# A change to a kernel

A Trainium2 kernel in Tile for eight cores. Each change is traced through the code before it is run; then its result is given, and at the end why.

## The inputs

From the reference program:

~~~python
kernel_name = 'mk_prb_d1_jaxref_r8_bf7ebf'
~~~

The reference program's inputs, by name, type and shape, before any split over the cores:

~~~text
L0_attn_x: bfloat16 [2, 1024, 256]
L0_attn_norm_w: bfloat16 [256]
L0_attn_norm_b: bfloat16 [256]
L0_attn_x_proj_w: bfloat16 [256, 256]
L0_attn_dt_proj_w: bfloat16 [256, 128]
L0_attn_dt_proj_b: bfloat16 [256]
L0_attn_A_log: bfloat16 [256, 64]
L0_attn_D_param: bfloat16 [256]
L0_attn_out_proj_w: bfloat16 [256, 256]
L0_ffn_gate_w: bfloat16 [64, 256]
L0_ffn_gate_bias: bfloat16 [64]
L0_ffn_w_up_shared: bfloat16 [256, 512]
L0_ffn_w_down_shared: bfloat16 [512, 256]
L0_ffn_w1_experts: bfloat16 [64, 256, 128]
L0_ffn_w2_experts: bfloat16 [64, 128, 256]
~~~

## The kernel

This version passes the check below.

~~~python
import ml_dtypes
import numpy as np
import concourse.bass as bass
from concourse import mybir
dt = mybir.dt
ALU = mybir.AluOpType
AF = mybir.ActivationFunctionType
BF = dt.bfloat16
F32 = dt.float32
QUARTER = ("core_b", "hbm")
def input_shard_spec():
    return {
        "L0_attn_x": ("core_a", None, None),
        "L0_attn_dt_proj_w": (QUARTER, None),
        "L0_attn_dt_proj_b": (QUARTER,),
        "L0_attn_A_log": (QUARTER, None),
    }
def kernel(tc, ins, outs):
    with tc.manual_schedule():
        _body(tc, ins, outs)
def _body(tc, ins, outs):
    nc = tc.nc
    V, S, G, T, SY = nc.vector, nc.scalar, nc.gpsimd, nc.tensor, nc.sync
    ins = {n: t[tuple(slice(None) for _ in t.shape)] for n, t in ins.items()}
    out = outs[0][:, :, :]
    NJ, GJ = 32, 8
    J = [2 * i for i in range(8)] + [2 * i + 1 for i in range(8)] + [16 + 2 * i for i in range(8)]
    J += [16 + i for i in (1, 5, 9, 13, 3, 11, 7, 15)]
    CH = [(0, 2), (8, 2), (1, 2), (9, 2), (16, 2), (24, 2), (17, 4), (19, 4)]
    NH = 8
    DB = 6
    EPS = 1e-5
    scr_u = nc.dram_tensor("scr_u", [64, 1024], BF)[:, :]
    scr_w = nc.dram_tensor("scr_w", [64, 256], BF)[:, :]
    eye = nc.inline_tensor(np.eye(256).astype(ml_dtypes.bfloat16), name="eye256")[:, :]
    halves = nc.inline_tensor(np.kron(np.eye(2), np.ones((64, 1))).astype(np.float32), name="halves")[:, :]
    with tc.sbuf_pool(name="c", bufs=1) as P, tc.psum_pool(name="ps", bufs=1) as PS:
        def tl(name, shape, d=F32, **kw):
            return P.tile(shape, d, name=name, **kw)
        def bank(shape, d=F32, tag="hp"):
            return PS.tile(shape, d, name=tag, bufs=2 if tag == "hp" else 1)
        def two_banks():
            return PS.tile([128, 1024], F32, name="dtp", bufs=2)
        xs = tl("xs", [128, 10, 256], BF)
        x_in = ins["L0_attn_x"]
        def load_x(t0, t1):
            SY.dma_start(out=xs[:, t0:t1, :], in_=x_in[0, t0 * 128 : t1 * 128, :].rearrange("(t p) d -> p t d", p=128))
        load_x(0, 2)
        load_x(2, 4)
        xpw = tl("xpw", [128, 2, 256], BF)
        S.dma_start(out=xpw[:], in_=ins["L0_attn_x_proj_w"].rearrange("(a p) d -> p a d", p=128))
        S.preload_act_table_set("natural_log_exp_and_others")
        dtw = tl("dtw", [64, 128], BF)
        SY.dma_start(out=dtw[:], in_=ins["L0_attn_dt_proj_w"])
        vec = tl("vec", [128, 3, 2], BF)
        for i, nm in enumerate(("L0_attn_norm_w", "L0_attn_norm_b")):
            S.dma_start(out=vec[:, i, :], in_=ins[nm].rearrange("(p k) -> p k", k=2))
        alog = tl("alog", [64, 64], BF)
        S.dma_start(out=alog[:], in_=ins["L0_attn_A_log"])
        dtbr = tl("dtbr", [1, 64], BF)
        S.dma_start(out=dtbr[:], in_=ins["L0_attn_dt_proj_b"].unsqueeze(0))
        load_x(4, 8)
        pid = SY.partition_id()
        q = pid % 4
        seq = tl("seq", [128, 2, 64], BF)
        SY.dma_start(out=seq[:], in_=eye[:, bass.ds(q * 64, 64)].rearrange("(p k) m -> p k m", k=2))
        mine = tl("mine", [128, 1])
        SY.dma_start(out=mine[:], in_=halves[:, bass.ds(pid // 4, 1)])
        SY.dma_start(out=xs[:, 8:10, :],
                     in_=x_in[0, bass.ds(q * 256, 256), :].rearrange("(t p) d -> p t d", p=128))
        ones = tl("ones", [128, 128], BF)
        G.memset(ones[:], 1.0)
        ident = tl("ident", [128, 128], BF)
        G.affine_select(out=ident[:], in_=ones[:], pattern=[[-1, 128]], compare_op=ALU.is_equal,
                        fill=0.0, base=0, channel_multiplier=1)
        wps = PS.tile([128, 128], F32, name="hp", bufs=2)
        def dummies(n):
            for i in range(n):
                T.matmul(wps[:], lhsT=ones[:], rhs=ones[:], start=True, stop=True)
        dummies(30)
        lneps = tl("lneps", [128, 3])
        G.memset(lneps[:, 2:3], 1e-37)
        G.memset(lneps[:, 0:1], EPS * EPS)
        G.memset(lneps[:, 1:2], EPS)
        ident2 = tl("ident2", [128, 64], BF)
        G.tensor_add(out=ident2[:], in0=ident[:, 0:64], in1=ident[:, 64:128])
        sel = tl("sel", [128, 32, 2, 64], BF)
        for dh in range(2):
            G.tensor_copy(out=sel[:, :, dh, :],
                          in_=ident2[:, dh * 32 : dh * 32 + 32].unsqueeze(2).to_broadcast([128, 32, 64]))
        vecf = tl("vecf", [128, 3, 2])
        G.tensor_copy(out=vecf[:, 0:2], in_=vec[:, 0:2])
        alogd = tl("alogd", [64, 2, 64], BF)
        G.tensor_copy(out=alogd[:], in_=alog[:].unsqueeze(1).to_broadcast([64, 2, 64]))
        st = tl("st", [128, 10, 6])
        mv = tl("mv", [128, 10, 2])
        rr = tl("rr", [128, 8])
        r1 = tl("r1", [128, 2])
        Brep = tl("Brep", [128, 1024], BF)
        dth = tl("dth", [128, 2, 256], BF)
        uT = tl("uT", [128, 2, 256], BF)
        xhat = tl("ub", [128, 8, 256], BF, bufs=3)
        xnT = tl("wbc", [128, 2, 1024], BF, bufs=2)
        dtwT = tl("dtwT", [128, 64], BF)
        GT = tl("GT", [128, 2, 64], BF)
        xpB = tl("xpB", [128, 2, 2, 64], BF)
        xpC = tl("xpC", [128, 2, 2, 64], BF)
        Asc = tl("Asc", [128, 32])
        def bn(*ts):
            for t in ts:
                V.bn_stats(out=st[:, t, :], in_=xs[:, t, :])
        def aggr(*ts):
            for t in ts:
                V.bn_aggr(out=mv[:, t, :], in_=st[:, t, :])
        def rstd(t0, t1):
            rh = rr[:, t0:t1]
            S.activation(rh, mv[:, t0:t1, 1], AF.Ln, scale=1.0 + EPS, bias=lneps[:, 0:1])
            S.activation(rh, rh, AF.Exp, scale=-0.5)
        def normal(t, E=V):
            E.tensor_scalar(out=xhat[:, t, :], in0=xs[:, t, :], scalar1=mv[:, t, 0:1], scalar2=rr[:, t : t + 1],
                            op0=ALU.subtract, op1=ALU.mult)
        def xpose(h, c, k, ps):
            for t in range(2):
                T.transpose(ps[:, t * 128 : (t + 1) * 128], xhat[:, h * 4 + c * 2 + t, k::2], ident[:])
        def xn(on_act, h, c, k, ps):
            o = xnT[:, k, h * 512 + c * 256 : h * 512 + c * 256 + 256]
            if on_act:
                S.activation(o, ps, AF.Identity, scale=vecf[:, 0, k : k + 1], bias=vecf[:, 1, k : k + 1])
            else:
                V.tensor_scalar(out=o, in0=ps, scalar1=vecf[:, 0, k : k + 1], scalar2=vecf[:, 1, k : k + 1],
                                op0=ALU.mult, op1=ALU.add)
        def halves_mm(tag, w, h, row=None):
            ps = bank([128, 256], tag=tag)
            for hb in range(2):
                if row is not None:
                    T.matmul(ps[hb * 64 : hb * 64 + 64, :], lhsT=row, rhs=ones[0:1, :].unsqueeze(1).to_broadcast([1, 2, 128]),
                             start=True, stop=False)
            for hb in range(2):
                c0 = h * 512 + hb * 256
                for k in range(2):
                    T.matmul(ps[hb * 64 : hb * 64 + 64, :], lhsT=w[:, k, :], rhs=xnT[:, k, c0 : c0 + 256],
                             start=k == 0 and row is None, stop=k == 1)
            return ps
        zcs = {}
        def sp_abs(h, zps):
            zc = zcs[h] = tl("zc", [128, 256], F32, bufs=2)
            S.activation(zc[:], zps[:], AF.Abs)
        def sp_act(h):
            zc = zcs[h]
            S.activation(zc[:], zc[:], AF.Exp, scale=-1.0)
            S.activation(zc[:], zc[:], AF.Ln, bias=1.0)
        def sp_max(h, zps):
            V.scalar_tensor_tensor(out=dth[:, h, :], in0=zps[:], scalar=0.0, in1=zcs[h][:], op0=ALU.max, op1=ALU.add)
        def make_u(h, xqp):
            V.tensor_mul(out=uT[:, h, :], in0=xqp[:], in1=dth[:, h, :])
            for hb in range(2):
                store_u(h, hb, SY)
        def store_u(h, hb, E):
            c0 = h * 512 + hb * 256
            E.dma_start(out=scr_u[:, c0 : c0 + 256], in_=uT[hb * 64 : hb * 64 + 64, h, :])
        def b_mm(h):
            bps = bank([128, 512])
            for k in range(2):
                T.matmul(bps[:], lhsT=xpB[:, k].rearrange("p a b -> p (a b)"), rhs=xnT[:, k, h * 512 : h * 512 + 512],
                         start=k == 0, stop=k == 1)
            return bps
        def b_act(h, bps):
            S.activation(Brep[:, h * 512 : h * 512 + 512], bps[:], AF.Copy)
        ubs = {}
        def new_u(c):
            ubs[c] = tl("ub", [128, 4, 1024], BF, bufs=3)
        def load_u(c, sl=slice(0, 1024), i0=0, i1=4, dhs=(0, 1)):
            n, d0 = sl.stop - sl.start, CH[c][0] + i0 * CH[c][1]
            for dh in dhs:
                SY.dma_start(out=ubs[c][dh * 64 : dh * 64 + 64, i0:i1, sl],
                             in_=scr_u[dh * 32 + d0 : dh * 32 + CH[c][0] + (i1 - 1) * CH[c][1] + 1 : CH[c][1], sl]
                             .unsqueeze(0).to_broadcast([64, i1 - i0, n]))
        def load_tile_u(t, sl):
            for dh in range(2):
                SY.dma_start(out=u_of(t)[dh * 64 : dh * 64 + 64, sl],
                             in_=scr_u[dh * 32 + J[t], sl].unsqueeze(0).to_broadcast([64, sl.stop - sl.start]))
        def u_of(t):
            return ubs[t // 4][:, (J[t] - CH[t // 4][0]) // CH[t // 4][1]]
        def spread(ps, src, j, h):
            n = 512 if h is None else 256
            for hb in range(2):
                rhs = src[hb * 64 : hb * 64 + 64].rearrange("p h t -> p (h t)") if h is None else src[hb * 64 : hb * 64 + 64, h, :]
                T.matmul(ps[:, hb * 512 : hb * 512 + n],
                         lhsT=sel[hb * 64 : hb * 64 + 64, J[j]].rearrange("p a b -> p (a b)"),
                         rhs=rhs, start=True, stop=True)
        dAs, dbs, pu = {}, {}, {}
        def half_front(j, h, on_pe):
            ps = two_banks()
            spread(ps, dth, j, h)
            if on_pe:
                pu[j, h] = two_banks()
                spread(pu[j, h], uT, j, h)
            dA = dAs[j, h] = tl("dA", [128, 1024], F32, bufs=4)
            S.activation(dA[:, 0:512].rearrange("p (b t) -> p b t", b=2),
                         ps[:].rearrange("p (b t) -> p b t", b=2)[:, :, 0:256], AF.Exp, scale=Asc[:, J[j] : J[j] + 1])
        def half_db(j, h, on_dve=False):
            db = dbs[j, h] = tl("dbx", [128, 1024], BF, bufs=DB)
            sl = slice(h * 512, h * 512 + 512)
            if (j, h) in pu:
                V.tensor_mul(out=db[:, 0:512].rearrange("p (b t) -> p b t", b=2),
                             in0=pu[j, h][:].rearrange("p (b t) -> p b t", b=2)[:, :, 0:256],
                             in1=Brep[:, sl].rearrange("p (b t) -> p b t", b=2))
            else:
                (V if on_dve else G).tensor_mul(out=db[:, 0:512], in0=u_of(j)[:, sl], in1=Brep[:, sl])
        def half_scan(j, h, hg):
            V.tensor_tensor_scan(out=hg[:, j % GJ, h * 512 : h * 512 + 512], data0=dAs[j, h][:, 0:512],
                                 data1=dbs[j, h][:, 0:512], initial=hg[:, j % GJ, 511:512] if h else 0.0,
                                 op0=ALU.mult, op1=ALU.add)
        def front(j):
            ps = two_banks()
            spread(ps, dth, j, None)
            dA = dAs[j] = tl("dA", [128, 1024], F32, bufs=4)
            S.activation(dA[:].rearrange("p (h b t) -> p h b t", h=2, b=2),
                         ps[:].rearrange("p (b h t) -> p h b t", h=2, b=2), AF.Exp, scale=Asc[:, J[j] : J[j] + 1])
            db = dbs[j] = tl("dbx", [128, 1024], BF, bufs=DB)
            G.tensor_mul(out=db[:], in0=u_of(j), in1=Brep[:])
        def scan(j, hg):
            V.tensor_tensor_scan(out=hg[:, j % GJ, :], data0=dAs[j][:], data1=dbs[j][:], initial=0.0,
                                 op0=ALU.mult, op1=ALU.add)
        ps = bank([128, 64], BF, tag="yp")
        T.transpose(ps[:], dtw[:], ident[0:64, 0:64])
        dummies(9)
        bn(0, 1)
        aggr(0, 1)
        rstd(0, 2)
        S.activation(dtwT[:], ps[:], AF.Copy)
        gps = bank([128, 2, 64], tag="acc")
        for k in range(2):
            T.matmul(gps[:, k, :], lhsT=xpw[:, 0, k::2], rhs=dtwT[:], start=True, stop=True)
        pbc = bank([128, 2, 128], BF, tag="yp")
        for k in range(2):
            T.transpose(pbc[:, k, :], xpw[:, 1, k::2], ident[:])
        bn(2, 3)
        aggr(2, 3)
        normal(0)
        normal(1)
        rstd(2, 4)
        normal(2)
        normal(3)
        S.activation(GT[:], gps[:], AF.Copy)
        S.activation(xpB[:], pbc[:, :, 0:64].unsqueeze(2).to_broadcast([128, 2, 2, 64]), AF.Copy)
        xps = [[bank([128, 256], BF) for k in range(2)], [two_banks()[:].bitcast(BF)[:, 0:256] for k in range(2)]]
        for c in range(2):
            for k in range(2):
                xpose(0, c, k, xps[c][k])
        for c in range(2):
            for k in range(2):
                xn(k == 0, 0, c, k, xps[c][k][:, :])
        bn(4, 5, 6, 7)
        aggr(4, 5, 6, 7)
        S.activation(xpC[:], pbc[:, :, 64:128].unsqueeze(2).to_broadcast([128, 2, 2, 64]), AF.Copy)
        zps0 = halves_mm("acc", GT, 0, dtbr[:])
        aps = bank([128, 64])
        T.matmul(aps[:], lhsT=alogd[:].rearrange("p a b -> p (a b)"), rhs=ident[0:64, 0:64], start=True, stop=True)
        sp_abs(0, zps0)
        S.activation(Asc[0:64, :], aps[0:64, 0:32], AF.Exp)
        S.activation(Asc[64:128, :], aps[64:128, 32:64], AF.Exp)
        G.tensor_scalar_mul(out=Asc[:], in0=Asc[:], scalar1=-1.0)
        sp_act(0)
        rstd(4, 8)
        xqp0 = halves_mm("yp", seq, 0)
        bps0 = b_mm(0)
        b_act(0, bps0)
        sp_max(0, zps0)
        w1s, w2s, wbs = {}, {}, {}
        ROOTED = (5,)
        def load_wbc(c, parts=1):
            w = wbs[c] = tl("wbc", [128, 16, 256], BF, bufs=2)
            n = 16 // parts
            es = [e for e in range(0, 16, n) if c * 4 + e // 4 + 1 not in ROOTED or n > 4]
            for e in es:
                SY.dma_start(out=w[:, e : e + n],
                             in_=scr_w[c * 16 + e : c * 16 + e + n, :].unsqueeze(0).to_broadcast([128, n, 256]))
        def load_w1(c, e0=0, e1=8):
            if e0 == 0:
                w1s[c] = tl("w1", [128, 8, 256], BF, bufs=4)
            SY.dma_start(out=w1s[c][:, e0:e1],
                         in_=ins["L0_ffn_w1_experts"][c * 8 + e0 : c * 8 + e1].rearrange("e (p k) i -> p e (k i)", k=2))
        def load_w2(c, e0=0, e1=8):
            if e0 == 0:
                w2s[c] = tl("w2", [128, 8, 256], BF, bufs=4)
            SY.dma_start(out=w2s[c][:, e0:e1],
                         in_=ins["L0_ffn_w2_experts"][c * 8 + e0 : c * 8 + e1].rearrange("e p d -> p e d"))
        def load_experts(c):
            load_w1(c)
            load_w2(c)
        gw = tl("gw", [64, 256], BF)
        SY.dma_start(out=gw[:], in_=ins["L0_ffn_gate_w"])
        gb = tl("gb", [128, 64], BF)
        SY.dma_start(out=gb[:], in_=ins["L0_ffn_gate_bias"].unsqueeze(0).to_broadcast([128, 64]))
        wo = tl("wo", [128, 2, 256], BF)
        SY.dma_start(out=wo[:], in_=ins["L0_attn_out_proj_w"].rearrange("(a p) d -> p a d", p=128))
        SY.dma_start(out=vec[:, 2, :], in_=ins["L0_attn_D_param"].rearrange("(p k) -> p k", k=2))
        load_w1(0)
        make_u(0, xqp0)
        wup = tl("wup", [128, 2, 512], BF)
        wdn = tl("wdn", [128, 4, 256], BF)
        mvo = tl("mvo", [128, 2, 2])
        SY.dma_start(out=mvo[:], in_=mv[:, bass.ds(q * 2, 2), :])
        for c in range(2):
            new_u(c)
        nmr = tl("nmr", [128, 2])
        identf = tl("identf", [128, 128], F32)
        G.tensor_copy(out=identf[:], in_=ident[:])
        Wc = tl("Wc", [128, 4, 512], BF)
        G.memset(Wc[:].bitcast(F32), 0.0)
        xn1T = tl("xn1T", [128, 2, 256], BF)
        xn1 = tl("xn1", [128, 2, 256], F32)
        xn1Tf = tl("xn1Tf", [128, 2, 256], F32)
        gwT = tl("gwT", [128, 2, 64], F32)
        sc = tl("scb", [128, 2, 64], F32, bufs=2)
        sb = tl("scb", [128, 2, 64], F32, bufs=2)
        rw = tl("rw", [128, 2, 64], BF)
        def router_s():
            S.activation(r1[:], mvo[:, :, 1], AF.Ln, bias=lneps[:, 1:2])
            S.activation(r1[:], r1[:], AF.Exp, scale=-0.5)
            G.tensor_mul(out=nmr[:], in0=mvo[:, :, 0], in1=r1[:])
            G.tensor_scalar_mul(out=nmr[:], in0=nmr[:], scalar1=-1.0)
        def router_a():
            for t in range(2):
                S.activation(xn1[:, t, :], xs[:, 8 + t, :], AF.Identity, scale=r1[:, t : t + 1], bias=nmr[:, t : t + 1])
        def router_b():
            ps = bank([128, 128], BF)
            for k in range(2):
                T.transpose(ps[:, k * 64 : (k + 1) * 64], gw[:, k::2], ident[0:64, 0:64])
            S.activation(gwT[:].rearrange("p a b -> p (a b)"), ps[:], AF.Copy)
            for k in range(2):
                ps = bank([128, 256])
                for t in range(2):
                    T.transpose(ps[:, t * 128 : (t + 1) * 128], xn1[:, t, k::2], identf[:])
                S.activation(xn1Tf[:, k, :], ps[:], AF.Copy)
            G.tensor_copy(out=xn1T[:], in_=xn1Tf[:])
        def router_l():
            lps = bank([128, 2, 64])
            for t in range(2):
                for k in range(2):
                    T.matmul(lps[:, t, :], lhsT=xn1Tf[:, k, t * 128 : (t + 1) * 128], rhs=gwT[:, k, :],
                             start=k == 0, stop=k == 1)
            S.activation(sc[:], lps[:], AF.Exp, scale=-1.0)
            S.activation(sc[:], sc[:], AF.Ln, bias=1.0)
            S.activation(sc[:], sc[:], AF.Exp, scale=-1.0)
        def router_c():
            m8 = tl("gwT", [128, 16, 8], F32)
            V.tensor_add(out=sb[:], in0=sc[:], in1=gb[:].unsqueeze(1).to_broadcast([128, 2, 64]))
            yield
            for t in range(2):
                for g in range(8):
                    V.max(out=m8[:, t * 8 + g, :], in_=sb[:, t, g * 8 : g * 8 + 8])
                yield
            gs = tl("gs", [128, 2, 8], F32)
            V.tensor_add(out=gs[:].rearrange("p a b -> p (a b)"), in0=m8[:, :, 0], in1=m8[:, :, 1])
            yield
            g8 = tl("g8", [128, 2, 8], F32)
            t8 = tl("t8", [128, 2, 8], F32)
            mk = tl("mk", [128, 2, 8], F32)
            ms = tl("identf", [128, 2, 64], F32)
            for t in range(2):
                V.max(out=g8[:, t, :], in_=gs[:, t, :])
            yield
            V.tensor_tensor(out=mk[:], in0=gs[:], in1=g8[:, :, 3:4].to_broadcast([128, 2, 8]), op=ALU.is_lt)
            yield
            V.scalar_tensor_tensor(out=ms[:].rearrange("p t (a b) -> p (t a) b", b=8),
                                   in0=mk[:].rearrange("p t a -> p (t a)").unsqueeze(2).to_broadcast([128, 16, 8]),
                                   scalar=-1e30, in1=sb[:].rearrange("p t (a b) -> p (t a) b", b=8),
                                   op0=ALU.mult, op1=ALU.add)
            yield
            for t in range(2):
                V.max(out=t8[:, t, :], in_=ms[:, t, :])
            yield
            sm = tl("ssum", [128, 2], F32)
            for t in range(2):
                V.scalar_tensor_tensor(out=ms[:, t, :], in0=ms[:, t, :], scalar=t8[:, t, 5:6], in1=sc[:, t, :],
                                       op0=ALU.is_ge, op1=ALU.mult, accum_out=sm[:, t : t + 1])
            yield
            V.tensor_scalar_add(out=sm[:], in0=sm[:], scalar1=1e-20)
            yield
            V.reciprocal(out=sm[:], in_=sm[:])
            yield
            V.scalar_tensor_tensor(out=rw[:], in0=ms[:], scalar=2.5, in1=sm[:].unsqueeze(2).to_broadcast([128, 2, 64]),
                                   op0=ALU.mult, op1=ALU.mult)
            yield
        def router_d(sqw):
            wps = bank([64, 256], BF)
            for t in range(2):
                T.transpose(wps[:, t * 128 : (t + 1) * 128], rw[:, t, :], ident[:])
            wT = tl("wT", [64, 256], BF)
            S.activation(wT[:], wps[:], AF.Copy)
            S.activation(sqw[:], rw[:], AF.Ln, bias=lneps[:, 2:3])
            S.activation(sqw[:], sqw[:], AF.Exp, scale=0.5)
            load_u(3, dhs=(0,))
            SY.dma_start(out=scr_w, in_=wT[:])
            load_u(3, dhs=(1,))
            load_wbc(0, 2)
            load_experts(3)
        def c_weights():
            cps = bank([128, 64])
            for k in range(2):
                T.matmul(cps[:], lhsT=xpC[:, k].rearrange("p a b -> p (a b)"), rhs=xnT[:, k, 0:64],
                         start=k == 0, stop=k == 1)
            for dh in range(2):
                p = slice(dh * 64, dh * 64 + 64)
                S.activation(Wc[p, :, dh * 16 : dh * 16 + 496 : 33], cps[p, :].rearrange("p (a s) -> p a s", a=4), AF.Copy)
        hg = tl("hg", [128, GJ, 1024], BF, bufs=2)
        def hscan(j, h):
            half_scan(j, h, hg)
        def xn_act(c):
            ps = bank([128, 2, 256], BF)
            for k in range(2):
                xpose(1, c, k, ps[:, k, :])
            for k in range(2):
                xn(True, 1, c, k, ps[:, k, :])
        half_front(0, 0, True)
        normal(4)
        normal(5)
        normal(6, G)
        normal(7, G)
        half_db(0, 0)
        hscan(0, 0)
        xn_act(0)
        half_front(1, 0, True)
        half_db(1, 0)
        xn_act(1)
        hscan(1, 0)
        router_s()
        load_w2(0, 0, 4)
        load_tile_u(3, slice(0, 512))
        load_u(1, slice(0, 512), 0, 2)
        load_u(1, slice(0, 512), 2, 4)
        load_w2(0, 4, 8)
        zps1 = halves_mm("acc", GT, 1, dtbr[:])
        sp_abs(1, zps1)
        sp_act(1)
        half_front(2, 0, True)
        half_db(2, 0)
        xqp1 = halves_mm("yp", seq, 1)
        bps1 = b_mm(1)
        sp_max(1, zps1)
        make_u(1, xqp1)
        b_act(1, bps1)
        hscan(2, 0)
        load_w1(1)
        load_u(0, slice(512, 1024), 1)
        load_u(1, slice(512, 1024))
        SY.dma_start(out=wup[:], in_=ins["L0_ffn_w_up_shared"].rearrange("(p k) i -> p k i", k=2))
        SY.dma_start(out=wdn[:], in_=ins["L0_ffn_w_down_shared"].rearrange("(b p) d -> p b d", p=128))
        new_u(2)
        load_u(2)
        load_w2(1)
        load_experts(2)
        half_front(3, 0, False)
        half_db(3, 0)
        half_front(4, 0, False)
        half_db(4, 0)
        hscan(3, 0)
        router_a()
        half_front(5, 0, False)
        half_db(5, 0)
        hscan(4, 0)
        half_front(6, 0, False)
        half_db(6, 0)
        hscan(5, 0)
        half_front(7, 0, False)
        half_db(7, 0)
        half_front(0, 1, True)
        router_b()
        half_front(1, 1, False)
        half_db(1, 1)
        router_l()
        hscan(6, 0)
        half_db(0, 1)
        rc = router_c()
        hscan(7, 0)
        c_weights()
        zb = tl("wo", [128, 512], BF)
        ys = [tl(f"ys{g}", [128, 16, 128], BF) for g in range(2)]
        own = tl("xn1", [128, 4, 64, 2], BF)
        zall = tl("zall", [128, 8, 512], BF)
        WoTp = tl("xn1Tf", [128, 2, 2, 256], BF)
        WoTD = tl("xpw", [128, 2, 256], BF)
        state = {"first": True}
        def accumulate(lhsT, rhs, last):
            for t in range(2):
                T.matmul(acc[:, t, :], lhsT=lhsT(t), rhs=rhs, start=state["first"] and t == 0, stop=last,
                         skip_group_check=True)
            state["first"] = False
        def parts_of(c):
            return 4 if any(4 * c < f <= 4 * c + 4 for f in ROOTED) else 1
        ON_POOL = (2, 4, 7, 9, 11, 13)
        rs, ss, avs = {}, {}, {}
        later = []
        pairs = [64, 66] + list(range(0, 64, 2))
        NP, NQ = len(pairs), len(pairs) // 2
        def pair_up(p):
            e0 = pairs[p]
            f, t = p // 2, p % 2
            if t == 0:
                rs[f] = tl("r", [128, 4, 256], BF, bufs=2)
            if e0 < 64 and e0 % 8 == 6 and e0 // 8 + 4 < 8:
                later.append((load_w1, e0 // 8 + 4))
            if f in ROOTED:
                q0 = pairs[2 * f]
                hp = bank([128, 4, 128])
                for k in range(2):
                    T.matmul(hp[:], lhsT=xn1T[:, k, t * 128 : (t + 1) * 128],
                             rhs=w1s[q0 // 8][:, q0 % 8 : q0 % 8 + 4, k * 128 : (k + 1) * 128], start=k == 0, stop=k == 1)
                rt = rs[f][:].rearrange("p a b -> p (a b)").rearrange("p (t e i) -> p t e i", t=2, e=4)
                for e in range(4):
                    S.activation(rt[:, t, e, :], hp[:, e, :], AF.Relu, scale=sqw[:, t, q0 + e : q0 + e + 1])
                return
            hp = bank([128, 2, 256])
            for i in range(2):
                for k in range(2):
                    if e0 < 64:
                        lw = w1s[e0 // 8][:, e0 % 8 + i, k * 128 : (k + 1) * 128]
                    else:
                        lw = wup[:, k, (e0 - 64 + i) * 128 : (e0 - 63 + i) * 128]
                    T.matmul(hp[:, i, :], lhsT=lw, rhs=xn1T[:, k, :], start=k == 0, stop=k == 1)
            S.activation(rs[p // 2][:, p % 2 * 2 : p % 2 * 2 + 2, :], hp[:], AF.Relu)
        def quad_sq(f):
            s = ss[f] = tl("s", [128, 4, 256], BF, bufs=4)
            src = rs[f]
            if f in ROOTED:
                rt = src[:].rearrange("p a b -> p (a b)").rearrange("p (t e i) -> p t e i", t=2, e=4)
                src = bank([128, 4, 256], BF)
                for t in range(2):
                    for e in range(4):
                        T.transpose(src[:, e, t * 128 : (t + 1) * 128], rt[:, t, e, :], ident[:])
            S.activation(s[:], src[:], AF.Square)
        def quad_mul(f, on_pool):
            avs[f] = ss[f]
            e0 = pairs[2 * f]
            if e0 < 64:
                if f not in ROOTED:
                    a = avs[f] = tl("a", [128, 4, 256], BF, bufs=3)
                    (G if on_pool else V).tensor_mul(out=a[:], in0=ss[f][:], in1=wbs[e0 // 16][:, e0 % 16 : e0 % 16 + 4, :])
                if e0 % 16 == 12 and e0 // 16 + 2 < 4:
                    later.append((lambda c: load_wbc(c, parts_of(c)), e0 // 16 + 2))
        def pair_down(p):
            a, e0 = avs[p // 2], pairs[p]
            for i in range(2):
                rhs = w2s[e0 // 8][:, e0 % 8 + i, :] if e0 < 64 else wdn[:, e0 - 64 + i, :]
                accumulate(lambda t: a[:, p % 2 * 2 + i, t * 128 : (t + 1) * 128], rhs, False)
            if e0 < 64 and e0 % 8 == 6 and e0 // 8 + 4 < 8:
                later.append((load_w2, e0 // 8 + 4))
        def y_part(yp, hg, s0, s1):
            o = yp[:].rearrange("p (j k) -> p j k", k=16)
            for i in range(s0, s1):
                for a in range(4):
                    T.matmul(o[a * 32 : a * 32 + 32], lhsT=Wc[:, a, i * 32 : i * 32 + 32], rhs=hg[:, :, a * 16 + i :: 64],
                             start=i == 0, stop=i == 15, skip_group_check=True)
        wop = tl("uT", [128, 2, 2, 128], BF)
        def out_weights():
            G.tensor_copy(out=vecf[:, 2], in_=vec[:, 2])
            for k in range(2):
                ps = bank([128, 2, 128], BF)
                for a in range(2):
                    T.transpose(ps[:, a, :], wo[:, a, k::2], ident[:])
                S.activation(WoTD[:, k, :], ps[:].rearrange("p a b -> p (a b)"), AF.Copy, scale=vecf[:, 2, k : k + 1])
            for a in range(2):
                for dh in range(2):
                    G.tensor_copy(out=wop[:, a, dh, :].rearrange("p (g q j) -> p g q j", g=2, q=4),
                                  in_=wo[:, a, :].rearrange("p (q h g j) -> p h g q j", q=4, h=2, g=2)[:, dh])
        def turn_weights(g):
            for dh in range(2):
                ps = bank([128, 2, 128], BF)
                for a in range(2):
                    for b in range(2):
                        T.transpose(ps[b * 64 : b * 64 + 64, a, :], wop[:, a, dh, g * 64 : g * 64 + 64], ident[:])
                S.activation(WoTp[:, g, dh, :], ps[:].rearrange("p a b -> p (a b)"), AF.Copy,
                             scale=1.0 if g else mine[:, 0:1])
        sends = [(0, 8), (8, 16), (16, 24), (24, 31), (31, 32)]
        NS = len(sends)
        with tc.collective(replica_groups=[list(range(8))], shared_outs=[ys[0][:], ys[1][:], zall[:]], sems=NS + 1) as cc:
            incs = {}
            dests = [[(0, 0, 2, 8)], [(0, 1, 2, 8)], [(1, 0, 2, 8)], [(1, 1, 4, 4), (1, 3, 8, 2), (1, 7, 16, 1)],
                     [(1, 15, 16, 1)]]
            def send(i, tb):
                incs[i] = 0
                r0 = 0
                for g, p0, step, n in dests[i]:
                    incs[i] += cc.remote_dma_broadcast_einops(
                        ys[g][p0::step].rearrange("p k f -> p (k f)"), tb[r0 : r0 + n * 16, :],
                        remote_sem=cc.sems[i], repeat="R (j k) f -> S (R j) (k f)", sizes={"k": 16})
                    r0 += n * 16
            n_up = n_sq = n_mul = n_down = 0
            acc = None
            LA = 3
            def advance(want, last=False):
                nonlocal n_up, n_sq, n_mul, n_down
                while n_up < min(want, NP) or last and n_down < NP:
                    if n_up < NP:
                        pair_up(n_up)
                        n_up += 1
                    if n_sq < NQ and (n_up > 2 * n_sq + 2 or n_up == NP):
                        quad_sq(n_sq)
                        n_sq += 1
                    if n_mul < n_sq - (0 if n_sq == NQ else mul_lag):
                        quad_mul(n_mul, n_mul in ON_POOL)
                        n_mul += 1
                    for _ in range(2 if n_mul == NQ else 1):
                        if n_down < 2 * (n_mul - (0 if n_mul == NQ else 1)):
                            pair_down(n_down)
                            n_down += 1
            mul_lag, FLUSH = 2, 20
            PAIRED = (1, 3, 4, 5, 6, 7)
            for j in range(NH):
                if j + 2 < NH:
                    half_front(j + 2, 1, False)
                    half_db(j + 2, 1, j + 2 == NH - 1)
                else:
                    front(j + 2)
                if j == 2:
                    acc = PS.tile([128, 2, 256], F32, name="acc", bufs=1)
                if j in PAIRED:
                    advance(n_up + 1)
                if j == 4:
                    assert next(rc, None) is None
                    new_u(3)
                    sqw = tl("gwT", [128, 2, 64], F32)
                    router_d(sqw)
                hscan(j, 1)
                if j == 0:
                    out_weights()
                if j == 2:
                    turn_weights(0)
                for _ in range((0, 4, 5, 4)[j] if j < 4 else 0):
                    next(rc, None)
            new_u(4)
            load_u(4)
            load_wbc(1, parts_of(1))
            front(NH + 2)
            n_front = NH + 3
            yq = []
            waiting, turning, turned = [], [], {}
            yq.append([hg, 0, 0, None])
            def y_work(n):
                if not yq:
                    return
                it = yq[0]
                hg_, i, r0, yp = it
                m = (sends[i][1] - sends[i][0]) * 16
                if r0 == 0:
                    yp = it[3] = PS.tile([128, m], F32, name="yp", bufs=1) if i < NS - 1 else bank([128, m])
                it[2] = r1 = min(16, r0 + n)
                y_part(yp, hg_, r0, r1)
                if r1 == 16:
                    yb = tl("zc", [128, m], BF, bufs=2)
                    if i == NS - 1:
                        V.tensor_copy(out=yb[:], in_=yp[:])
                    else:
                        S.activation(yb[:], yp[:], AF.Copy)
                    turning.append((i, m, yb))
                    yq.pop(0)
            def turn(i, m, yb):
                tb = tl("scb", [m, 128], BF, bufs=2)
                tp = bank([m, 128], BF)
                T.transpose(tp[:], yb[:], ident[:])
                o = tb[:].rearrange("p (a s d) -> p a d s", d=2, a=4)
                ti = tp[:].rearrange("p (a d s) -> p a d s", d=2, a=4)
                if i < NS - 1:
                    S.activation(o, ti, AF.Copy)
                else:
                    V.tensor_copy(out=o, in_=ti)
                waiting.append((i, tb))
                turned[i] = j
            def warm(n):
                wps = two_banks()
                for i in range(n):
                    T.matmul(wps[:, 0:512], lhsT=ident[:], rhs=hg[:, 0, 0:512], start=i == 0, stop=i == n - 1)
            for j in range(NH, NJ - 1):
                if j % GJ == 0:
                    hg = tl("hg", [128, GJ, 1024], BF, bufs=2)
                if j == NH + FLUSH + 1:
                    S.activation(zb[:], acc[:].rearrange("p a b -> p (a b)"), AF.Copy)
                ahead = min(NJ - 1, j + (3 if j < NH + 15 else 2))
                while n_front <= ahead:
                    front(n_front)
                    n_front += 1
                if j == NH + FLUSH + 1:
                    incz = cc.remote_dma_broadcast_einops(zall[:], zb[:], remote_sem=cc.sems[NS], repeat="R p c -> S p R c")
                if j % 4 == 2 and j // 4 + 3 < 8:
                    new_u(j // 4 + 3)
                    load_u(j // 4 + 3)
                scan(j, hg)
                for f, c in [later.pop(0) for _ in range(len(later))]:
                    f(c)
                while waiting and j >= turned[waiting[0][0]] + (1 if waiting[0][0] == 2 else 3):
                    send(*waiting.pop(0))
                advance(6 + -(-(j - NH + 1) * (NP - 6) // FLUSH), j == NH + FLUSH)
                if j == NH + 2:
                    for k in range(2):
                        accumulate(lambda t: xn1T[:, k, t * 128 : (t + 1) * 128], WoTD[:, k, :], False)
                    T.matmul(acc[:], lhsT=ident[:], rhs=xs[:, 8:10, :], start=False, stop=False, skip_group_check=True)
                if j == NH + 14:
                    for i in range(2):
                        cc.wait_inc(cc.sems[i], incs[i], acquire=[ys[0][:]])
                    SY.dma_start(out=own[:].rearrange("p k t d -> p (k t d)"),
                                 in_=ys[0][:].rearrange("p k f -> p (k f)")[:, bass.ds(q * 512, 512)])
                if j == NH + 18:
                    for dh in range(2):
                        accumulate(lambda t: own[:, 2 * t : 2 * t + 2].rearrange("p k t d -> p (k t) d")[:, :, dh], WoTp[:, 0, dh, :], False)
                while turning:
                    turn(*turning.pop(0))
                if j == NJ - 2:
                    turn_weights(1)
                    warm(4)
                y_work(8)
                if j % GJ == GJ - 1:
                    yq.append([hg, j // GJ, 0, None])
            yq.append([hg[:, 0 : GJ - 1, :], 3, 0, None])
            scan(NJ - 1, hg)
            y_work(16)
            warm(2)
            turn(*turning.pop(0))
            while waiting:
                send(*waiting.pop(0))
            yq.append([hg[:, GJ - 1 : GJ, :], 4, 0, None])
            y_work(16)
            warm(1)
            turn(*turning.pop(0))
            send(*waiting.pop(0))
            cc.wait_inc(cc.sems[NS], incz, acquire=[zall[:]])
            last = [two_banks() for b in range(2)]
            ops = [[PS.tile([128, 512], F32, name=n, bufs=2 if n == "hp" else 1)[:] for n in ns] for ns in (("acc", "hp"), ("yp", "hp"))]
            for c in (1, 3):
                ops.insert(c, [last[b][:, c // 2 * 512 : c // 2 * 512 + 512] for b in range(2)])
            for c in (1, 3, 0, 2):
                T.matmul(ops[c][0], lhsT=ident[:], rhs=zall[:, c, :], start=True, stop=False, skip_group_check=True)
            for i in range(2, NS):
                cc.wait_inc(cc.sems[i], incs[i], acquire=[ys[1][:]])
        def tail_mm(c, i):
            for dh in range(2):
                for b in range(2):
                    p, t0 = slice(b * 64, b * 64 + 64), (c * 2 + i) * 128
                    T.matmul(ops[c][b][:, i * 256 : i * 256 + 256],
                             lhsT=ys[1][p].rearrange("p k (t d) -> p (k t) d", d=2)[:, t0 : t0 + 128, dh],
                             rhs=WoTp[p, 1, dh, :], start=b == 1 and dh == 0, stop=dh == 1, skip_group_check=True)
        obs = {}
        def tail_out(n, c, i):
            if c not in obs:
                obs[c] = tl("s", [128, 2, 2, 256], BF, bufs=4)
            o = obs[c][:, :, i]
            sl = slice(i * 256, i * 256 + 256)
            S.activation(o[:, 0], ops[c][0][:, sl], AF.Copy)
            V.tensor_add(out=o[:, 1], in0=ops[c][1][:, sl], in1=zall[:, 4 + c, sl])
            if n < 6:
                tail_store(c, i, (SY, G, SY, SY, G, SY)[n])
        def tail_store(c, i, E):
            t0 = c * 256 + i * 128
            E.dma_start(out=out[:, t0 : t0 + 128, :].rearrange("b p d -> p b d"), in_=obs[c][:, :, i])
        units = ((1, 0), (0, 0), (2, 0), (1, 1), (0, 1), (2, 1), (3, 0), (3, 1))
        for n in range(3):
            tail_mm(*units[n])
        for n, (c, i) in enumerate(units):
            tail_out(n, c, i)
            if n + 3 < 8:
                tail_mm(*units[n + 3])
        for n in (6, 7):
            tail_store(*units[n], (S, SY)[n - 6])
~~~

## The check

Each version is built for the chip and then run in the instruction-level simulator with its race detector on. The run must end, and the outputs must be finite and agree with the reference within bounds. A version can fail by a data race, a semaphore race, a deadlock, NaN or inf, wrong values, a read of memory that it has not written, or a refusal by the build. The simulator fills memory that was never written with NaN and refuses most reads of bytes that still belong to an earlier tile. Tile gives a tile its slot at its first write; tiles of one tag take their slots in the order in which the code first writes them, while other ready work may be reordered; a deadlock over slots is found when the kernel is built.

## Change 1, to the kernel above

~~~diff
--- before.py
+++ after.py
@@ -547,11 +547,11 @@
                 accumulate(lambda t: a[:, p % 2 * 2 + i, t * 128 : (t + 1) * 128], rhs, False)
             if e0 < 64 and e0 % 8 == 6 and e0 // 8 + 4 < 8:
                 later.append((load_w2, e0 // 8 + 4))
-        def y_part(yp, hg, s0, s1):
-            o = yp[:].rearrange("p (j k) -> p j k", k=16)
+        def y_part(yp, hg, s0, s1, k0=0, nk=16):
+            o = yp[:].rearrange("p (j k) -> p j k", k=nk)
             for i in range(s0, s1):
                 for a in range(4):
-                    T.matmul(o[a * 32 : a * 32 + 32], lhsT=Wc[:, a, i * 32 : i * 32 + 32], rhs=hg[:, :, a * 16 + i :: 64],
+                    T.matmul(o[a * 32 : a * 32 + 32], lhsT=Wc[:, a, i * 32 : i * 32 + 32], rhs=hg[:, :, k0 * 64 + a * 16 + i : (k0 + nk) * 64 : 64],
                              start=i == 0, stop=i == 15, skip_group_check=True)
         wop = tl("uT", [128, 2, 2, 128], BF)
         def out_weights():
@@ -573,20 +573,23 @@
                         T.transpose(ps[b * 64 : b * 64 + 64, a, :], wop[:, a, dh, g * 64 : g * 64 + 64], ident[:])
                 S.activation(WoTp[:, g, dh, :], ps[:].rearrange("p a b -> p (a b)"), AF.Copy,
                              scale=1.0 if g else mine[:, 0:1])
-        sends = [(0, 8), (8, 16), (16, 24), (24, 31), (31, 32)]
+        sends = [(0, 8), (8, 16), (16, 24), (24, 31), (31, 32), (31, 32)]
         NS = len(sends)
         with tc.collective(replica_groups=[list(range(8))], shared_outs=[ys[0][:], ys[1][:], zall[:]], sems=NS + 1) as cc:
             incs = {}
             dests = [[(0, 0, 2, 8)], [(0, 1, 2, 8)], [(1, 0, 2, 8)], [(1, 1, 4, 4), (1, 3, 8, 2), (1, 7, 16, 1)],
-                     [(1, 15, 16, 1)]]
+                     [(1, 15, 16, 1)], [(1, 15, 16, 1)]]
+            def ks_of(i):
+                return (0, 16) if i < 4 else ((i - 4) * 8, 8)
             def send(i, tb):
                 incs[i] = 0
                 r0 = 0
                 for g, p0, step, n in dests[i]:
+                    k0, nk = ks_of(i)
                     incs[i] += cc.remote_dma_broadcast_einops(
-                        ys[g][p0::step].rearrange("p k f -> p (k f)"), tb[r0 : r0 + n * 16, :],
-                        remote_sem=cc.sems[i], repeat="R (j k) f -> S (R j) (k f)", sizes={"k": 16})
-                    r0 += n * 16
+                        ys[g][p0::step][:, k0 : k0 + nk].rearrange("p k f -> p (k f)"), tb[r0 : r0 + n * nk, :],
+                        remote_sem=cc.sems[i], repeat="R (j k) f -> S (R j) (k f)", sizes={"k": nk})
+                    r0 += n * nk
             n_up = n_sq = n_mul = n_down = 0
             acc = None
             LA = 3
@@ -643,11 +646,12 @@
                     return
                 it = yq[0]
                 hg_, i, r0, yp = it
-                m = (sends[i][1] - sends[i][0]) * 16
+                k0, nk = ks_of(i)
+                m = (sends[i][1] - sends[i][0]) * nk
                 if r0 == 0:
-                    yp = it[3] = PS.tile([128, m], F32, name="yp", bufs=1) if i < NS - 1 else bank([128, m])
+                    yp = it[3] = PS.tile([128, m], F32, name="yp", bufs=1) if i < 4 else bank([128, m])
                 it[2] = r1 = min(16, r0 + n)
-                y_part(yp, hg_, r0, r1)
+                y_part(yp, hg_, r0, r1, k0, nk)
                 if r1 == 16:
                     yb = tl("zc", [128, m], BF, bufs=2)
                     if i == NS - 1:
@@ -657,7 +661,7 @@
                     turning.append((i, m, yb))
                     yq.pop(0)
             def turn(i, m, yb):
-                tb = tl("scb", [m, 128], BF, bufs=2)
+                tb = tl("scb", [m, 128], BF, bufs=2) if i < 4 else tl(("identf", "gwT")[i - 4], [m, 128], BF)
                 tp = bank([m, 128], BF)
                 T.transpose(tp[:], yb[:], ident[:])
                 o = tb[:].rearrange("p (a s d) -> p a d s", d=2, a=4)
@@ -713,52 +717,65 @@
                 if j % GJ == GJ - 1:
                     yq.append([hg, j // GJ, 0, None])
             yq.append([hg[:, 0 : GJ - 1, :], 3, 0, None])
-            scan(NJ - 1, hg)
+            for h in range(2):
+                sl = slice(h * 512, h * 512 + 512)
+                V.tensor_tensor_scan(out=hg[:, GJ - 1, sl], data0=dAs[NJ - 1][:, sl], data1=dbs[NJ - 1][:, sl],
+                                     initial=hg[:, GJ - 1, 511:512] if h else 0.0, op0=ALU.mult, op1=ALU.add)
             y_work(16)
             warm(2)
             turn(*turning.pop(0))
             while waiting:
                 send(*waiting.pop(0))
-            yq.append([hg[:, GJ - 1 : GJ, :], 4, 0, None])
-            y_work(16)
-            warm(1)
-            turn(*turning.pop(0))
-            send(*waiting.pop(0))
+            for h in range(2):
+                yq.append([hg[:, GJ - 1 : GJ, :], 4 + h, 0, None])
+                y_work(16)
+                warm(1)
+                turn(*turning.pop(0))
+                send(*waiting.pop(0))
             cc.wait_inc(cc.sems[NS], incz, acquire=[zall[:]])
             last = [two_banks() for b in range(2)]
             ops = [[PS.tile([128, 512], F32, name=n, bufs=2 if n == "hp" else 1)[:] for n in ns] for ns in (("acc", "hp"), ("yp", "hp"))]
             for c in (1, 3):
                 ops.insert(c, [last[b][:, c // 2 * 512 : c // 2 * 512 + 512] for b in range(2)])
-            for c in (1, 3, 0, 2):
+            def tail_z(c):
                 T.matmul(ops[c][0], lhsT=ident[:], rhs=zall[:, c, :], start=True, stop=False, skip_group_check=True)
-            for i in range(2, NS):
-                cc.wait_inc(cc.sems[i], incs[i], acquire=[ys[1][:]])
-        def tail_mm(c, i):
-            for dh in range(2):
-                for b in range(2):
-                    p, t0 = slice(b * 64, b * 64 + 64), (c * 2 + i) * 128
-                    T.matmul(ops[c][b][:, i * 256 : i * 256 + 256],
-                             lhsT=ys[1][p].rearrange("p k (t d) -> p (k t) d", d=2)[:, t0 : t0 + 128, dh],
-                             rhs=WoTp[p, 1, dh, :], start=b == 1 and dh == 0, stop=dh == 1, skip_group_check=True)
-        obs = {}
-        def tail_out(n, c, i):
-            if c not in obs:
-                obs[c] = tl("s", [128, 2, 2, 256], BF, bufs=4)
-            o = obs[c][:, :, i]
-            sl = slice(i * 256, i * 256 + 256)
-            S.activation(o[:, 0], ops[c][0][:, sl], AF.Copy)
-            V.tensor_add(out=o[:, 1], in0=ops[c][1][:, sl], in1=zall[:, 4 + c, sl])
-            if n < 6:
-                tail_store(c, i, (SY, G, SY, SY, G, SY)[n])
-        def tail_store(c, i, E):
-            t0 = c * 256 + i * 128
-            E.dma_start(out=out[:, t0 : t0 + 128, :].rearrange("b p d -> p b d"), in_=obs[c][:, :, i])
-        units = ((1, 0), (0, 0), (2, 0), (1, 1), (0, 1), (2, 1), (3, 0), (3, 1))
-        for n in range(3):
-            tail_mm(*units[n])
-        for n, (c, i) in enumerate(units):
-            tail_out(n, c, i)
-            if n + 3 < 8:
-                tail_mm(*units[n + 3])
-        for n in (6, 7):
-            tail_store(*units[n], (S, SY)[n - 6])
+            def tail_mm(c, i):
+                for dh in range(2):
+                    for b in range(2):
+                        p, t0 = slice(b * 64, b * 64 + 64), (c * 2 + i) * 128
+                        T.matmul(ops[c][b][:, i * 256 : i * 256 + 256],
+                                 lhsT=ys[1][p].rearrange("p k (t d) -> p (k t) d", d=2)[:, t0 : t0 + 128, dh],
+                                 rhs=WoTp[p, 1, dh, :], start=b == 1 and dh == 0, stop=dh == 1, skip_group_check=True)
+            obs = {}
+            def tail_out(c, i):
+                if c not in obs:
+                    obs[c] = tl("s", [128, 2, 2, 256], BF, bufs=4)
+                o = obs[c][:, :, i]
+                sl = slice(i * 256, i * 256 + 256)
+                S.activation(o[:, 0], ops[c][0][:, sl], AF.Copy)
+                V.tensor_add(out=o[:, 1], in0=ops[c][1][:, sl], in1=zall[:, 4 + c, sl])
+            def store(c, i, E):
+                t0 = c * 256 + i * 128
+                E.dma_start(out=out[:, t0 : t0 + 128, :].rearrange("b p d -> p b d"), in_=obs[c][:, :, i])
+            for h in range(2):
+                c0, c1 = 2 * h, 2 * h + 1
+                for i in (5,) if h else (2, 3, 4):
+                    cc.wait_inc(cc.sems[i], incs[i], acquire=[ys[1][:, 8 * h : 8 * h + 8] if i > 3 else ys[1][:]])
+                tail_z(c0)
+                tail_z(c1)
+                tail_mm(c0, 0)
+                tail_mm(c1, 0)
+                tail_out(c0, 0)
+                store(c0, 0, SY)
+                tail_mm(c0, 1)
+                tail_out(c1, 0)
+                store(c1, 0, G)
+                tail_mm(c1, 1)
+                tail_out(c0, 1)
+                if h == 0:
+                    store(c0, 1, SY)
+                tail_out(c1, 1)
+                if h == 0:
+                    store(c1, 1, G)
+            store(2, 1, S)
+            store(3, 1, SY)
~~~

### Trace

1. Hunks in order.
- `y_part`: gains `k0`, `nk`; touches the `rhs` column slice of `hg` and the view of `yp`.
- `sends`/`dests`: a sixth entry, `NS` 5 to 6, `sems=NS + 1` 6 to 7; `ks_of` new.
- `send`: destination is sliced `[:, k0 : k0 + nk]`, source rows are `n * nk`.
- `y_work`: `m` uses `nk`; the tag test becomes `i < 4`.
- `turn`: `tb` for i = 4, 5 moves from tag `scb` to `identf` and `gwT`.
- Last scan is split in two; the last send is done twice.
- Tail: moved inside the collective, reordered in two halves, with sem 5 waited for between them and its acquire narrowed.

2. `y_part` indices. For sends 0 to 3, `ks_of` gives (0, 16), and the slice is `a*16+i : 1024 : 64`, 16 columns, as before. For i = 4 it is `a*16+i : 512 : 64`: at a=0, i=0 the columns are 0, 64, ..., 448 (8 of them); at a=3, i=15 they are 63, 127, ..., 511 (8). For i = 5 it starts at 512+a*16+i and ends below 1024: 512..960 and 575..1023, again 8. `hg[:, 7:8, :]` gives 1 × 8 moving columns, and `o` is `[128, 1, 8]`. The shapes agree. `start=i == 0` clears one bank × quadrant, and each `a` has its own quadrant (32 partitions), so no group clears another's bits.

3. Split scan. The first trip writes `hg[:, 7, 0:512]` with initial 0.0. The second writes 512:1024 with `initial=hg[:, GJ - 1, 511:512]`. `front` wrote `dA` in order `p h b t`, so columns 0:512 are the first 512 tokens; `db` is `u_of(j)` times `Brep`, in the same token order. Is the carried value read stale? The Trainium skill's VectorE page warns that a pipeline drain does not make a same-engine read of a `[P,1]` scalar safe without a semaphore. The read is an ordinary tile access that overlaps the preceding write, so Tile draws the edge and the wait. The state passes through bf16 once, for one of the 32 state rows per partition group, a rounding that is small beside bf16 storage of `hg` itself. All operands start at partition 0, so no quadrant mismatch arises.

4. Send rows. i = 4: m = (32-31)*8 = 8. `yp` is `bank([128, 8])`, `yb` is `[128, 8]`, `tp` and `tb` are `[8, 128]`. In `turn`, `"p (a s d) -> p a d s"` with a=4, d=2 gives s=16 on both sides, independent of the row count. The transpose has an even run of 128 bf16 elements, so the pairing rule of 2-byte transposes is met. In `send`, `p0=15, step=16` names partitions 15, 31, ..., 127: 8 partitions, one for each R. The destination is `[8, 8*128]`; the source `tb[0:8, :]` with `k=8` gives j=1 and rows `(R 1)`, columns `(k f)` of 1024. These match. For i = 3 the offsets are 0, 64, 96, ending at 112 = 7*16, unchanged.

5. Do sends 4 and 5 together fill what the old one filled? Old: partitions 15::16, k 0:16. New: k 0:8 on sem 4, k 8:16 on sem 5. The union is the same, and they are disjoint.

6. `tb` slots. Is `identf` or `gwT` still live? `identf` holds `identf`, last read in `router_b`, then `ms`, last read by the `rw` write in `router_c`, exhausted by `assert next(rc, None) is None` at j=4. `gwT` holds the gate weights, `m8`, then `sqw`, last read in `pair_up` for f = 5, far before the end of the j loop. Each slot is 512 B a partition; `tb` needs 256 B. Nothing takes either tag after `tb`, so a remote DMA that reads `tb` late meets no overwriter. The slot question closes there.

7. Other tags. `zc` has 2 slots for yb3, yb4, yb5: yb5 waits for the transpose of yb3, which PE has already queued. `hp` has 2 slots: yp4, tp4, yp5, tp5; yp5 needs yp4 copied by ScalarE, tp5 needs tp4 copied. The copies are queued on ScalarE ahead of anything that waits for tp5. `y_work` for i = 4 now copies on ScalarE, because `i == NS - 1` names 5; either engine may read PSUM. No cycle.

8. Queues `yq`, `turning`, `waiting`. After item 3, each trip appends one item, `y_work(16)` finishes it at r1=16, `turn` pops it and appends to `waiting`, and `send` pops that. `incs[4]` and `incs[5]` are set before either wait. `incz` is tied to `cc.sems[NS]`, index 6 at both uses, inside 7 semaphores. Sems 0 and 1 are waited for at j=22, 2 to 5 in the tail, 6 before it: one wait for each, each with its own increments, so no wait can be met by another send's increments.

9. Tail reads against the late remote write. At h = 0 the waits are sems 2, 3 (acquire all of `ys[1]`) and 4 (acquire k 0:8). `tail_mm(c, i)` takes `t0 = (c*2+i)*128` in a `(k t)` axis with 64 t per k: c=0, i=0 reads k 0:2; c=1, i=1 reads t0=384, k 6:8. At h = 1, c=2, i=0 has t0=512, k 8:10; c=3, i=1 has t0=896, k 14:16. So does any h = 0 read touch bytes that send 5 may still be writing? Send 5 writes bytes 2048 to 4095 of a row; h = 0 reads bytes below 2048. Disjoint. The h = 1 reads overlap the acquire `ys[1][:, 8:16]` of sem 5, which lies before them in program order, and sems 2 and 3 were acquired over the whole tile earlier.

10. PSUM in the tail. `ops[0]` = (acc, hp), `ops[1]` = the first halves of `last[0]`, `last[1]`, `ops[2]` = (yp, hp), `ops[3]` = the second halves. Eight different banks. First writes by tag: dtp `last[0]` in `tail_z(1)`, then `last[1]` in `tail_mm(1, 0)`; hp `ops[0][1]` at h = 0, `ops[2][1]` at h = 1. With b = 0, `tail_z` starts over 512 columns and both `tail_mm` trips accumulate with start False. With b = 1, the i = 1 start clears the bits of the bank but not the finished i = 0 data, and no accumulation into i = 0 follows. `tail_out(c, 0)` is traced before `tail_mm(c, 1)` for c0 and c1 alike, and Tile serializes same-bank accesses by two engines. The extra `warm(1)` takes a dtp slot nobody reads, free before `last`.

11. Stores. h = 0: (0,0) SY, (1,0) G, (0,1) SY, (1,1) G. h = 1: (2,0) SY, (3,0) G, then (2,1) S and (3,1) SY after the loop. Eight units, each after its `tail_out`. `obs` uses four `s` slots of 2048 B, the size of the existing `s` tile. `tail_out` on VectorE has one PSUM input and one from `zall`, so the one-PSUM-input rule holds.

12. Can the second wait hang? Every core issues sends 4 and 5 before any of the last waits, so no core's send depends on another core's tail. Whichever queue holds the wait for sem 5, the h = 0 work ahead of it needs only sems 2, 3, 4 and 6. The builder's treatment of a partial acquire and of the collective's exit after the tail is not printed; the verdict does not rest on it.

13. Weighing: no fault was met. The riskiest new access is the h = 0 read of `ys[1]` while send 5 is in flight. It is closed by `k0, nk = ks_of(i)` in `send` together with `t0 = (c * 2 + i) * 128`, which keep the two on different bytes, and the h = 1 reads are closed by the wait on sem 5. The forecast is that the version passes.

Verdict before the run: it passes the check (chance of passing: 81 in 100).

### Result

The version passed the check.

## Why change 1 passed

A near version deadlocked:

~~~text
concourse.bass_interp.DeadlockException: Deadlock detected!
 Core 3 deadlocked waiting for Sem111 (PE_88), sem=908 is_ge 913 in instruction I-1831
 Core 3 deadlocked waiting for Sem111 (PE_88), sem=908 is_ge 914 in instruction I-1832
 Core 
~~~

From that version to this one:

~~~diff
--- before.py
+++ after.py
@@ -760,6 +760,6 @@
             for h in range(2):
                 c0, c1 = 2 * h, 2 * h + 1
-                for i in (2, 3, 4 + h):
-                    cc.wait_inc(cc.sems[i], incs[i], acquire=[ys[1][:, 8 * h : 8 * h + 8]])
+                for i in (5,) if h else (2, 3, 4):
+                    cc.wait_inc(cc.sems[i], incs[i], acquire=[ys[1][:, 8 * h : 8 * h + 8] if i > 3 else ys[1][:]])
                 tail_z(c0)
                 tail_z(c1)
~~~

Sends 2 and 3 fill rows of `ys[1]` across all sixteen k, so both tail halves need them, yet each count arrives only once. By default `cc.wait_inc` executes nothing; it declares that a semaphore will gain a count, and later accesses to the `acquire=` buffers wait (settled rule).

The easiest break was therefore announcing a send twice. The near version looped over `(2, 3, 4 + h)`, so `incs[2]` and `incs[3]` were declared once at h = 0 and again at h = 1, while `send` ran once for each. The second announcement asks for increments that no core sends. By that rule the h = 1 `tail_mm` reads of `ys[1]`, which lie inside the second acquire, never start.

The message fits: instructions on core 3 wait for `Sem111 (PE_88)` at 913 and 914 while it stays at 908, so TensorE has stopped. It does not name the instruction TensorE stopped on.

Here `for i in (5,) if h else (2, 3, 4):` declares each semaphore once, and `if i > 3 else ys[1][:]` widens the acquire of 2 and 3 to the whole tile. The h = 1 reads thus stay covered without a second declaration. Semaphore 4 acquires k 0:8 and semaphore 5 acquires k 8:16, the columns that each half reads.

The trace in hindsight. The forecast was right. Step 8 counted "one wait for each", and step 9 noted that 2 and 3 were "acquired over the whole tile earlier"; these are the two facts that matter. Neither says that a repeated declaration would demand a second count, so the closest risk was closed without being named. Step 12 is loose in "Whichever queue holds the wait for sem 5": `cc.wait_inc` itself holds no queue by default; later accesses to the acquired bytes wait. Step 12 also left the partial acquire open, and the pass settles in the simulator that this form works. The other recounted numbers hold: 112 rows for send 3, bytes 2048 to 4095 for send 5, k 6:8 and 14:16 for the last reads of each half. Chip behaviour was not run.

To carry over. When a tail is split so that two parts need the same remote send, check that each semaphore's count is declared with `cc.wait_inc` once per send, with an `acquire=` covering every later reader's bytes.
